# A change to a kernel

A Trainium2 kernel in raw Bass. Each change is traced through the code before it is run; then its result is given, and at the end why.

## The inputs

From the reference program:

~~~python
kernel_name = 'mk_prb_d1_jaxref_r4_ad87c6'
~~~

The reference program's inputs, by name, type and shape:

~~~text
L0_attn_x: float32 [2, 2048, 256]
L0_attn_slope_rate: float32 [8, 1, 1]
L0_attn_qkvu_w: float32 [1024, 256]
L0_attn_qkvu_b: float32 [1024]
L0_attn_out_w: float32 [256, 256]
L0_attn_out_b: float32 [256]
L0_attn_theta: float32 [8, 1, 32]
L0_ffn_w_router: float32 [256, 8]
L0_ffn_w1: float32 [8, 256, 1024]
L0_ffn_b1: float32 [8, 1024]
L0_ffn_w2: float32 [8, 1024, 256]
L0_ffn_b2: float32 [8, 256]
~~~

## The kernel

This version passes the check below. Parts that the changes do not touch are left out, as marked.

~~~python
from contextlib import ExitStack
import numpy as np
import concourse.bass as bass
from concourse import mybir
F32 = mybir.dt.float32
F16 = mybir.dt.float16
BF16 = mybir.dt.bfloat16
I32 = mybir.dt.int32
U32 = mybir.dt.uint32
ALU = mybir.AluOpType
ACT = mybir.ActivationFunctionType
AX = mybir.AxisListType
P = 128
BATCH, SEQ, D = 2, 2048, 256
HEADS, HD = 8, 32
EXPERTS, FF = 8, 1024
KC = D // P
CHUNKS = SEQ // P
TILES = BATCH * CHUNKS
FC = FF // P
SORTED = TILES + EXPERTS - 1
ROW = D + 2
NOBODY = 1 << 20
LN_EPS = 1e-5
RMS_EPS = 1e-6
TWO_PI_A = 6.28125
TWO_PI_B = float(2 * np.pi - TWO_PI_A)
ROUND = 1.5 * 2.0 ** 23
PI_IN = 3.1415925
WPIECE = 2048
PIECES = 2 * EXPERTS
KV, RT, Q, U = 0, 512, 520, 776
PCOLS = 4 * D + EXPERTS
XS = 256.0
SLOT = 1792
V_AT, X_AT, COS_AT, SIN_AT, STATE_AT = 512, 768, 1024, 1280, 1536
DISPATCH_STEP = 4
assert TILES == 2 * CHUNKS
PIECE_STEP = {k: min(-(-(k + 1) * WPIECE // SLOT), CHUNKS) + 1 for k in range(PIECES - 2)}
def rows_of(step):
    return range(2 * (step - DISPATCH_STEP), 2 * (step - DISPATCH_STEP) + 2)
def pieces_of(b, step):
    return [k for k in PIECE_STEP if b == BATCH - 1 and PIECE_STEP[k] == step]
PEEL = 6
MOE_PEEL = 7
MOE_ROWS = 8
PADS = SORTED - TILES
def need(engine, sem, count):
    if not isinstance(count, int) or count > 0:
        engine.wait_ge(sem, count)
def live(t, n):
    return not isinstance(t, int) or 0 <= t < n
def steps(eng, n, lead, lag, step):
    pairs = (n - lead - PEEL) // 2
    for t in range(-lead, PEEL):
        step(t, t & 1)
    with eng.Fori(0, pairs) as k:
        step(k * 2 + PEEL, 0)
        step(k * 2 + PEEL + 1, 1)
    for t in range(PEEL + 2 * pairs, n + lag):
        step(t, t & 1)
# ... lines 62 to 74 left out
def view(t, off, cols):
    return t[:, bass.ds(off, cols)]
def build(nc, x, slope, wqkvu, bqkvu, wout, bout, theta, wexp, b1, b2, out, xn_d, sorted_d):
    ctx = ExitStack()
    with ctx:
        def sb(name, cols, dt=F32):
            return ctx.enter_context(nc.sbuf_tensor(name, [P, cols], dt))
        region = sb("region", PIECES * WPIECE)
        at = [0]
        def part(cols):
            at[0] += cols
            return region[:, at[0] - cols:at[0]]
# ... lines 87 to 96 left out
        def state(c):
            return region[:, bass.ds(c * SLOT + STATE_AT, D)]
# ... lines 99 to 160 left out
        ps = [ctx.enter_context(nc.psum_tensor(f"bank{i}", [P, 512], F32)) for i in range(8)]
        xT_bank, kv_bank, lg_bank = (ps[0], ps[5]), (ps[1], ps[6]), (ps[2], ps[7])
        S = {}
        for n in """theta_in const_in wp_in xn_ready xT_psum xhi_ready xlo_ready kv_psum k_act v_ready lg_ready rope_k kT_psum kT_ready
            k_now v_now state_psum state_ready stat var_ready rstd_ready pad_set pad_out q_psum q_act rope_q qT_psum
            q_moved s_psum s_masked w_part w_ready u_psum o_psum o_moved z_ready ms_psum ms_ready rms_ready xb_ready
            y_psum y_ready gp_const angle tab sines mask_part rows bias_t bias_in es_ready
            route_a pad_step route_act route_pe route_b disp_tag ssq_ready tot_ready scale_step scale_ready hi_ready lo_ready
            b_late b1_sum b1_tot xt_psum moe_xhi moe_xlo h_rows_psum h_rows_ready h_psum h_ready hhi_ready hlo_ready ye_psum y_summed ye_ready
            ids_ready""".split():
            S[n] = ctx.enter_context(nc.semaphore(n))
        for n, k in (("x_in", 2), ("xn_out", 2), ("row_out", 2), ("disp_in", 4), ("disp_out", 4), ("w_in", 3),
                     ("xs_in", MOE_ROWS), ("ye_out", 4)):
            S[n] = [ctx.enter_context(nc.semaphore(f"{n}{i}")) for i in range(k)]
        block = ctx.enter_context(nc.Block())
        def piece_in(k):
            return spare[:, :] if k % 3 == 2 else stg[:, (k % 3) * WPIECE:(k % 3 + 1) * WPIECE]
        def piece_parts(k):
            p = region[:, k * WPIECE:(k + 1) * WPIECE].bitcast(F16)
            return p[:, 0:WPIECE], p[:, WPIECE:2 * WPIECE]
        @block.sync
        def _(sp):
            sp.dma_start(stg[:, 0:2 * PCOLS], wqkvu).then_inc(S["wp_in"], 16)
            def load_x(b, i, par):
                if live(i, CHUNKS):
                    g = b * CHUNKS + i
                    need(sp, S["x_in"][par], 8 * (g - par))
                    if b:
                        sp.wait_ge(S["row_out"][par], 8 * (i - par) + 16)
                    sp.dma_start(view(xy, i * D, D), x[bass.ds(g * P, P), :]).then_inc(S["x_in"][par], 16)
            def load_piece(k):
                if k == 2:
                    sp.wait_ge(S["route_b"], 3)
                sp.wait_ge(S["lo_ready"], max(k - 1, 1))
                sp.wait_ge(S["hi_ready"], max(k - 1, 1))
                sp.dma_start(piece_in(k), wexp[:, k * WPIECE:(k + 1) * WPIECE]).then_inc(S["w_in"][k % 3], 16)
            for b in range(BATCH):
                def step_a(t, par, b=b):
                    if not (b and isinstance(t, int) and t < 0):
                        load_x(b, t + 4, par)
                    if live(t, CHUNKS):
                        g = b * CHUNKS + t
                        sp.wait_ge(S["xn_ready"], g + 1)
                        sp.dma_start(xn_d[bass.ds(g * P, P), :], xn[:, par * D:(par + 1) * D]).then_inc(S["xn_out"][par], 16)
                steps(sp, CHUNKS, 4, 0, step_a)
                def step_b(t, par, b=b):
# ... lines 207 to 209 left out
                    if live(i, CHUNKS):
                        g = b * CHUNKS + i
                        need(sp, S["o_psum"], g)
                        sp.dma_start(v_now, view(ring, i * SLOT + V_AT, D)).then_inc(S["v_now"], 16)
                    for k in pieces_of(b, t - 2):
                        if k + 3 < PIECES:
                            load_piece(k + 3)
                    i = t - 4
                    if live(i, CHUNKS):
                        g = b * CHUNKS + i
                        sp.wait_ge(S["y_ready"], g + 1)
                        need(sp, S["row_out"][par], 8 * (g - par))
                        sp.dma_start(out[bass.ds(g * P, P), :], view(xy, i * D, D)).then_inc(S["row_out"][par], 16)
                    if live(t, CHUNKS):
                        g = b * CHUNKS + t
                        need(sp, S["s_psum"], 2 * g)
                        sp.wait_ge(S["kT_ready"], (b + 1) * CHUNKS)
                        sp.dma_start(kT_now, view(ring, t * SLOT, 512)).then_inc(S["k_now"], 16)
                sp.wait_ge(S["v_ready"], (b + 1) * CHUNKS)
                if b < BATCH - 1:
                    steps(sp, CHUNKS, 0, 4, step_b)
                else:
                    load_piece(0)
                    load_piece(1)
                    for t in range(CHUNKS + 4):
                        step_b(t, t & 1)
                        if t == DISPATCH_STEP:
                            load_piece(2)
            for slot in range(4):
                sp.wait_ge(S["disp_out"][slot], 16 * TILES // 4)
            sp.wait_ge(S["pad_out"], 16 * PADS)
            for q in range(2):
                sp.wait_ge(S["row_out"][q], 8 * TILES)
            def load_sorted(t, slot):
                need(sp, S["ye_ready"], t - 6)
                need(sp, S["ids_ready"], t - 6)
                sp.dma_start(moe_rows[slot], sorted_d[bass.ds(t * P, P), :]).then_inc(S["xs_in"][slot], 16)
            moe_steps(sp, 0, load_sorted)
        @block.gpsimd
        def _(gp):
            K = S["gp_const"]
            gp.iota(ini[:, 0:CHUNKS], [[P, CHUNKS]], base=0, channel_multiplier=1).then_inc(K, 1)
            gp.wait_ge(K, 1)
            gp.tensor_copy(pos0[:, :], ini[:, 0:CHUNKS]).then_inc(K, 1)
            gp.memset(halfpi[:, :], float(np.pi / 2)).then_inc(K, 1)
            gp.memset(ident[:, :], 0.0).then_inc(K, 1)
            gp.memset(ones[:, :], 1.0).then_inc(K, 1)
            gp.memset(neghalf[:, :], -0.5).then_inc(K, 1)
            gp.wait_ge(K, 6)
            gp.affine_select(out=ident[:, :], in_=ident[:, :], compare_op=ALU.not_equal, fill=1.0,
                             base=0, pattern=[[-1, P]], channel_multiplier=1).then_inc(K, 1)
            gp.affine_select(out=upper[:, :], in_=ones[:, :], compare_op=ALU.is_gt, fill=0.0,
                             base=0, pattern=[[1, P]], channel_multiplier=-1).then_inc(K, 1)
            gp.wait_ge(K, 8)
            gp.memset(slots[:, :, STATE_AT:STATE_AT + D], 0.0).then_inc(K, 1)
            B = S["bias_t"]
            gp.memset(bias_p[:, :], 0.0).then_inc(B, 1)
            gp.wait_ge(S["bias_in"], 16)
            gp.tensor_copy(bias_part[0], bias_f).then_inc(B, 1)
            gp.wait_ge(B, 2)
            gp.tensor_tensor(bias_f, bias_f, bias_part[0], ALU.subtract).then_inc(B, 1)
            gp.wait_ge(B, 3)
            gp.tensor_copy(bias_part[1], bias_f).then_inc(B, 1)
            gp.wait_ge(B, 4)
            gp.tensor_tensor(bias_f, bias_f, bias_part[1], ALU.subtract).then_inc(B, 1)
            gp.wait_ge(B, 5)
            gp.tensor_copy(bias_part[2], bias_f).then_inc(B, 1)
            gp.wait_ge(S["ssq_ready"], 1)
            gp.partition_all_reduce(tot[:, PIECES:PIECES + 1], ssq[:, PIECES:PIECES + 1], P, bass.bass_isa.ReduceOp.add).then_inc(S["tot_ready"], 1)
            def angles(c):
                gp.tensor_scalar(view(ring, c * SLOT + SIN_AT, D), theta_row, view(pos0, c, 1), None, ALU.mult).then_inc(S["angle"], 1)
            gp.wait_ge(S["theta_in"], 16)
            angles(0)
            def deviation(b, t, par):
                g = b * CHUNKS + t
                need(gp, S["xn_ready"], g - 1)
                gp.wait_ge(S["var_ready"], g + 1)
                gp.tensor_tensor(rstd[:, par:par + 1], vare[:, par:par + 1], neghalf[:, :], ALU.pow).then_inc(S["rstd_ready"], 1)
            deviation(0, 0, 0)
            deviation(0, 1, 1)
            angles(1)
            for t in range(2, CHUNKS):
                deviation(0, t, t & 1)
                angles(t)
            gp.memset(qbd[:, :], 0.0).then_inc(K, 1)
            gp.iota(tag[:, :].bitcast(I32).rearrange("p (t c) -> p t c", c=2)[:, :, 1:2], [[P, TILES], [0, 1]], base=0,
                    channel_multiplier=1).then_inc(K, 1)
            gp.iota(ini[:, :], [[P, SORTED]], base=0, channel_multiplier=0).then_inc(K, 1)
            gp.wait_ge(K, 12)
            gp.tensor_copy(starts[:, :], ini[:, :]).then_inc(K, 1)
            gp.memset(pad_row[:, D:D + 1], 0.0).then_inc(S["pad_set"], 1)
            gp.memset(pad_row[:, D + 1:D + 2].bitcast(I32), NOBODY).then_inc(S["pad_set"], 1)
            gp.wait_ge(S["b1_sum"], 2)
            gp.partition_all_reduce(hsc[:, 8:16], hsc[:, 0:8], P, bass.bass_isa.ReduceOp.add).then_inc(S["b1_tot"], 1)
            def sum_piece(k):
                gp.wait_ge(S["ssq_ready"], k + 2)
                gp.partition_all_reduce(tot[:, k:k + 1], ssq[:, k:k + 1], P, bass.bass_isa.ReduceOp.add).then_inc(S["tot_ready"], 1)
            for b in range(BATCH):
                if b:
                    for t in range(4):
                        deviation(b, t, t & 1)
                    with gp.Fori(0, (CHUNKS - 4) // 2) as k:
                        deviation(b, k * 2 + 4, 0)
                        deviation(b, k * 2 + 5, 1)
                def step_b(t, par, b=b):
                    for k in pieces_of(b, t - 1):
                        sum_piece(k)
                    i = t - 1
                    if live(i, CHUNKS):
                        g = b * CHUNKS + i
                        w = w_now[:, (1 - par) * D:(2 - par) * D]
                        need(gp, S["o_psum"], g - 1)
                        need(gp, S["w_ready"], g)
                        gp.tensor_tensor(w, final_state, state(i + 1),
                                         ALU.subtract).then_inc(S["w_part"], 1)
                        gp.tensor_tensor(w_term, state(i), es_row[:, :], ALU.mult).then_inc(S["w_part"], 1)
                        gp.wait_ge(S["w_part"], 2 * g + 2)
                        gp.tensor_tensor(w, w, w_term, ALU.add).then_inc(S["w_ready"], 1)
                    if live(t, CHUNKS):
                        gp.tensor_tensor(view(xy, t * D, D), view(xy, t * D, D), bout_row, ALU.add).then_inc(S["xb_ready"], 1)
                    i = t - 3
                    if live(i, CHUNKS):
                        g = b * CHUNKS + i
                        q = 1 - par
                        need(gp, S["y_ready"], g - 1)
                        gp.wait_ge(S["ms_ready"], g + 1)
                        gp.tensor_tensor(rms[:, q:q + 1], mse[:, q:q + 1], neghalf[:, :], ALU.pow).then_inc(S["rms_ready"], 1)
                    if b == BATCH - 1 and t >= DISPATCH_STEP:
                        for r in rows_of(t):
                            dst = row_bufs[r % 4]
                            gp.wait_ge(S["disp_in"][r % 4], 16 * (r // 4 + 1))
                            gp.tensor_copy(dst[:, D:D + 2].bitcast(U32), tag[:, 2 * r:2 * r + 2].bitcast(U32)).then_inc(S["disp_tag"], 1)
                            gp.wait_ge(S["disp_tag"], r + 1)
                            gp.indirect_dma_start(sorted_d[:, :], bass.IndirectOffsetOnAxis(ap=posi[:, r:r + 1], axis=0),
                                                  dst, None).then_inc(S["disp_out"][r % 4], 16)
                        n = t - DISPATCH_STEP
                        if n < PADS:
                            gp.wait_ge(S["pad_set"], 2)
                            gp.indirect_dma_start(sorted_d[:, :], bass.IndirectOffsetOnAxis(ap=pad_posi[:, n:n + 1], axis=0),
                                                  pad_row[:, :], None).then_inc(S["pad_out"], 16)
                gp.wait_ge(S["state_ready"], 2 * (b + 1) * CHUNKS)
                gp.wait_ge(S["rows"], 2)
                gp.wait_ge(S["const_in"], 64)
                if b < BATCH - 1:
                    steps(gp, CHUNKS, 0, 3, step_b)
                else:
                    for t in range(CHUNKS + DISPATCH_STEP):
                        if t == DISPATCH_STEP:
                            gp.wait_ge(S["route_b"], 3)
                        if t == CHUNKS + DISPATCH_STEP - 1:
                            for k in range(PIECES - 2, PIECES):
                                sum_piece(k)
                        step_b(t, t & 1)
            for q in range(2):
                gp.wait_ge(S["row_out"][q], 8 * TILES)
            last_row = gp.to_reg(TILES * P - 1)
            for t in range(SORTED):
                slot = t % 4
                gp.wait_ge(S["ye_ready"], t + 1)
                gp.wait_ge(S["ids_ready"], t + 1)
                gp.indirect_dma_start(out[:, :], bass.IndirectOffsetOnAxis(ap=ids[:, slot:slot + 1], axis=0),
                                      moe_y[slot], None, bounds_check=last_row, oob_is_err=False,
                                      compute_op=ALU.add).then_inc(S["ye_out"][slot], 16)
            for slot in range(4):
                gp.wait_ge(S["ye_out"][slot], 16 * len(range(slot, SORTED, 4)))
        @block.scalar
        def _(act):
            C = S["const_in"]
            act.dma_start(theta_row, theta[0:1, :].broadcast_to([P, D])).then_inc(S["theta_in"], 16)
            act.dma_start(bias_f, bqkvu).then_inc(S["bias_in"], 16)
            act.dma_start(slope_bc[:, :], slope[0:1, :].broadcast_to([P, HEADS])).then_inc(C, 16)
            act.dma_start(wo_sb, wout).then_inc(C, 16)
            act.dma_start(bout_row, bout[0:1, :].broadcast_to([P, D])).then_inc(C, 16)
            act.dma_start(b1_cols[:, :], b1).then_inc(C, 16)
            act.wait_ge(C, 64)
            act.activation(es[:, :], slope_bc[:, :], ACT.Exp).then_inc(S["es_ready"], 1)
            act.wait_ge(S["es_ready"], 1)
            act.activation(hsc[:, 0:EXPERTS], es[:, :], ACT.Silu).then_inc(S["es_ready"], 1)
            act.wait_ge(S["wp_in"], 16)
            act.activation(w_hi, stg[:, 0:2 * PCOLS], ACT.Square, accum_out=ssq[:, PIECES:PIECES + 1]).then_inc(S["ssq_ready"], 1)
            act.wait_ge(S["bias_t"], 6)
            for q in range(3):
                act.dma_start(bias_p[32 * q:32 * q + 1, :], bias_part[q]).then_inc(S["bias_in"], 16)
            act.wait_ge(S["scale_ready"], 1)
            act.activation(w_hi, stg[:, 0:2 * PCOLS], ACT.Copy, scale=scale[:, PIECES:PIECES + 1]).then_inc(S["hi_ready"], 1)
            act.wait_ge(S["gp_const"], 3)
            def sines(c, par):
                r, size = angle_now[par], size_now[par]
                act.wait_ge(S["tab"], 5 * c + 5)
                act.activation(size, r, ACT.Abs).then_inc(S["sines"], 1)
                act.wait_ge(S["sines"], 3 * c + 1)
                act.activation(view(ring, c * SLOT + SIN_AT, D), r, ACT.Sin).then_inc(S["sines"], 1)
                act.activation(view(ring, c * SLOT + COS_AT, D), size, ACT.Sin, scale=-1.0, bias=halfpi[:, 0:1]).then_inc(S["sines"], 1)
            def square_piece(k):
                act.wait_ge(S["w_in"][k % 3], 16 * (k // 3 + 1))
                act.activation(piece_parts(k)[0], piece_in(k), ACT.Square,
                               accum_out=ssq[:, k:k + 1]).then_inc(S["ssq_ready"], 1)
            def high_piece(k):
                act.wait_ge(S["scale_ready"], k + 3)
                act.activation(piece_parts(k)[0], piece_in(k), ACT.Copy,
                               scale=scale[:, k:k + 1]).then_inc(S["hi_ready"], 1)
            for b in range(BATCH):
                def step_a(t, par, b=b):
                    if live(t, CHUNKS):
                        g = b * CHUNKS + t
                        act.wait_ge(S["xT_psum"], g + 1)
                        act.activation(view(ring, t * SLOT + X_AT, P).bitcast(F16), xT_bank[par][:, 0:D], ACT.Copy,
                                       scale=XS).then_inc(S["xhi_ready"], 1)
                    i = t - 1
                    if b == 0 and live(i, CHUNKS):
                        sines(i, 1 - par)
                    if live(i, CHUNKS):
                        g = b * CHUNKS + i
                        q = 1 - par
                        act.wait_ge(S["kv_psum"], g + 1)
                        need(act, S["rope_k"], 2 * (g - 1))
                        act.activation(act_k[:, q * D:(q + 1) * D], kv_bank[q][:, 0:D], ACT.Silu, scale=inv_p[:, :]).then_inc(S["k_act"], 1)
                        act.activation(view(ring, i * SLOT + V_AT, D), kv_bank[q][:, D:2 * D], ACT.Copy, scale=inv_p[:, :]).then_inc(S["v_ready"], 1)
                        act.activation(view(logits, g * EXPERTS, EXPERTS), lg_bank[q][:, 0:EXPERTS],
                                       ACT.Copy, scale=inv_p[:, :]).then_inc(S["lg_ready"], 1)
                    i = t - 2
                    if live(i, CHUNKS):
                        g = b * CHUNKS + i
                        act.wait_ge(S["kT_psum"], g + 1)
                        act.activation(view(ring, i * SLOT, 512), ps[3][:, :], ACT.Copy).then_inc(S["kT_ready"], 1)
                if b:
                    act.wait_ge(S["s_psum"], 2 * b * CHUNKS)
                    act.wait_ge(S["o_psum"], b * CHUNKS)
                    act.wait_ge(S["rope_q"], 2 * b * CHUNKS)
                else:
                    act.wait_ge(S["scale_ready"], 2)
                steps(act, CHUNKS, 0, 2, step_a)
                def step_b(t, par, b=b):
                    i = t - 1
                    if live(i, CHUNKS):
                        g = b * CHUNKS + i
                        q = 1 - par
                        act.wait_ge(S["qT_psum"], g + 1)
                        need(act, S["s_psum"], 2 * g)
                        for h in range(2):
                            act.activation(qbd[64 * h:64 * h + 64, :].rearrange("p (a h n) -> p a h n", a=4, h=2)[:, :, h, :],
                                           ps[0][64 * h:64 * h + 64, :].rearrange("p (a n) -> p a n", a=4),
                                           ACT.Copy).then_inc(S["q_moved"], 1)
                        need(act, S["o_psum"], g - 1)
                        act.activation(qT[:, q * 512:(q + 1) * 512], ps[0][:, :], ACT.Copy).then_inc(S["q_moved"], 1)
                    if live(t, CHUNKS):
                        g = b * CHUNKS + t
                        act.wait_ge(S["q_psum"], g + 1)
                        need(act, S["rope_q"], 2 * (g - 1))
                        act.activation(act_k[:, par * D:(par + 1) * D], ps[1 + par][:, 0:D], ACT.Silu, scale=inv_p[:, :]).then_inc(S["q_act"], 1)
                    for k in pieces_of(b, t - 1):
                        high_piece(k)
                    i = t - 2
                    if live(i, CHUNKS):
                        g = b * CHUNKS + i
                        act.wait_ge(S["o_psum"], g + 1)
                        need(act, S["z_ready"], 2 * g)
                        act.activation(oT, ps[5][:, 0:D], ACT.Copy).then_inc(S["o_moved"], 1)
                        need(act, S["ms_psum"], g)
                        act.activation(osq, ps[5][:, 0:D], ACT.Square).then_inc(S["o_moved"], 1)
                    for k in pieces_of(b, t):
                        act.wait_ge(S["o_psum"], b * CHUNKS + t - 1)
                        square_piece(k)
                    if b == BATCH - 1 and t >= DISPATCH_STEP - 1:
                        for r in rows_of(t + 1):
                            need(act, S["disp_out"][r % 4], 16 * (r // 4))
                            act.dma_start(row_bufs[r % 4][:, 0:D], xn_d[r * P:(r + 1) * P, :]).then_inc(S["disp_in"][r % 4], 16)
                act.wait_ge(S["rope_k"], 2 * (b + 1) * CHUNKS)
                act.wait_ge(S["gp_const"], 10)
# ... lines 479 to 524 left out
        def _(dve):
            v = nc.vector
            T = S["tab"]
            def first_statistics(b):
                for t in range(2):
                    statistics(b, t, t)
                    dve.wait_ge(S["stat"], 2 * (b * CHUNKS + t) + 1)
                    variance(b, t, t)
# ... lines 533 to 550 left out
            E = S["scale_step"]
            count = [0]
            def chain(ins):
                count[0] += 1
                ins.then_inc(E, 1)
                dve.wait_ge(E, count[0])
            def power(total, e, up, down, done=None):
                chain(v.tensor_scalar(e, total.bitcast(I32), 23, None, ALU.logical_shift_right))
                chain(v.tensor_scalar(e, e, 3.0, None, ALU.add))
                chain(v.tensor_scalar(e, e, 1, None, ALU.logical_shift_right))
                chain(v.tensor_scalar(up.bitcast(I32), e, -1.0, 206.0, ALU.mult, ALU.add))
                chain(v.tensor_scalar(up.bitcast(I32), up.bitcast(I32), 23, None, ALU.logical_shift_left))
                chain(v.tensor_scalar(e, e, 48.0, None, ALU.add))
                last = v.tensor_scalar(down.bitcast(I32), e, 23, None, ALU.logical_shift_left)
                if done is None:
                    chain(last)
                else:
                    last.then_inc(done, 1)
            def routing(part):
                A, F = S["route_a"], S["pad_step"]
                def cols(a, n):
                    return spare[:, a:a + n]
                def by_tile(ap):
                    return ap.rearrange("p (t e) -> p t e", e=EXPERTS)
                def per_tile(ap):
                    return ap.rearrange("p (t a) -> p t a", a=1).broadcast_to([P, TILES, EXPERTS])
                TE = TILES * EXPERTS
# ... lines 578 to 584 left out
                L = by_tile(logits[:, :])
# ... lines 586 to 624 left out
                if part == 2:
# ... lines 626 to 646 left out
                    dve.wait_ge(A, 22)
                    v.tensor_scalar(exp_of[:, :], passed, float(EXPERTS - 1), None, ALU.min).then_inc(S["route_b"], 1)
                if part == 3:
                    v.tensor_tensor_scan(till, one[:, 0:EXPERTS], count_f, 0.0, ALU.mult, ALU.add).then_inc(F, 1)
# ... lines 651 to 666 left out
                    dve.wait_ge(F, 8)
                    v.tensor_copy(pad_posi[:, :], pad_sum[:, 0:PADS]).then_inc(S["route_b"], 1)
                    dve.wait_ge(S["route_act"], 1)
                    v.reduce_sum(red, by_tile(ex), AX.X).then_inc(A, 1)
                    dve.wait_ge(A, 23)
                    v.reciprocal(tag[:, 0::2], red).then_inc(S["route_b"], 1)
            def statistics(b, t, par):
                g = b * CHUNKS + t
                dve.wait_ge(S["x_in"][par], 8 * (g - par) + 16)
                v.bn_stats(st6[:, 6 * par:6 * par + 6], view(xy, t * D, D)).then_inc(S["stat"], 1)
            def variance(b, t, par):
                g = b * CHUNKS + t
                v.bn_aggr(mv[:, 2 * par:2 * par + 2], st6[:, 6 * par:6 * par + 6]).then_inc(S["stat"], 1)
                dve.wait_ge(S["stat"], 2 * g + 2)
                need(dve, S["rstd_ready"], g - 1)
                v.tensor_scalar(vare[:, par:par + 1], mv[:, 2 * par + 1:2 * par + 2], LN_EPS, None, ALU.add).then_inc(S["var_ready"], 1)
            def rope(src, dst, c, done):
                d4 = dst.rearrange("p (h s d) -> p h s d", h=HEADS, s=2)
                s3 = src.rearrange("p (h d) -> p h d", d=HD)
                for n, at_col in enumerate((COS_AT, SIN_AT)):
                    v.tensor_tensor(d4[:, :, n, :], s3, view(ring, c * SLOT + at_col, D).rearrange("p (h d) -> p h d", d=HD),
                                    ALU.mult).then_inc(done, 1)
            dve.wait_ge(S["tot_ready"], 1)
            pr = slice(PIECES, PIECES + 1)
            power(tot[:, pr], expo[:, pr], scale[:, pr], inv[:, pr])
            v.tensor_scalar(inv_p[:, :], inv[:, pr], 1.0 / XS, None, ALU.mult).then_inc(S["scale_ready"], 1)
            dve.wait_ge(S["gp_const"], 9)
            v.tensor_scalar(ones_s[:, :], ones[:, :], scale[:, pr], XS, ALU.mult, ALU.mult).then_inc(S["scale_ready"], 1)
            first_statistics(0)
            M = S["mask_part"]
            dve.wait_ge(S["es_ready"], 1)
            v.tensor_tensor(zT[:, 0:P], upper[:, :], ident[:, :], ALU.add).then_inc(M, 1)
            v.tensor_scalar(slope_bc[:, :], es[:, :], -1.0, None, ALU.add).then_inc(M, 1)
            dve.wait_ge(M, 2)
            for h in range(HEADS):
                ins = v.tensor_scalar(mask[:, h * P:(h + 1) * P], zT[:, 0:P], slope_bc[:, h:h + 1], 1.0, ALU.mult, ALU.add)
            ins.then_inc(S["rows"], 1)
            v.tensor_copy(es_row[:, :].rearrange("p (h d) -> p h d", d=HD),
                          es[:, :].rearrange("p (h a) -> p h a", a=1).broadcast_to([P, HEADS, HD])).then_inc(S["rows"], 1)
            dve.wait_ge(S["rows"], 2)
            dve.wait_ge(S["const_in"], 64)
            dve.wait_ge(S["es_ready"], 2)
            b1_tot, h_tot, h_up, h_down, s1, s2 = (hsc[:, a * 8:(a + 1) * 8] for a in range(1, 7))
            chain(v.tensor_tensor(b1_sq, b1_cols[:, :], b1_cols[:, :], ALU.mult))
            v.reduce_sum(hsc[:, 0:8], b1_sq.rearrange("p (e f) -> p e f", f=FC), AX.X).then_inc(S["b1_sum"], 2)
            dve.wait_ge(S["hi_ready"], 1)
            v.scalar_tensor_tensor(w_lo, stg[:, 0:2 * PCOLS], scale[:, pr], w_hi, ALU.mult, ALU.subtract).then_inc(S["lo_ready"], 1)
            def scale_piece(k):
                dve.wait_ge(S["tot_ready"], k + 2)
                power(tot[:, k:k + 1], expo[:, k:k + 1], scale[:, k:k + 1], inv[:, k:k + 1], S["scale_ready"])
            def low_piece(k):
                hi, lo = piece_parts(k)
                dve.wait_ge(S["hi_ready"], k + 2)
                v.scalar_tensor_tensor(lo, piece_in(k), scale[:, k:k + 1], hi,
                                       ALU.mult, ALU.subtract).then_inc(S["lo_ready"], 1)
            for b in range(BATCH):
                def step_a(t, par, b=b):
                    i = t + 2
                    measured = live(i, CHUNKS) and not (isinstance(t, int) and i < 2)
                    tables = b == 0 and live(t, CHUNKS)
                    if measured:
                        statistics(b, i, par)
                    if tables:
                        reduce_angles(0, t, par)
                    if measured:
                        dve.wait_ge(S["stat"], 2 * (b * CHUNKS + i) + 1)
                    i = t + 1
                    if live(i, CHUNKS):
                        g = b * CHUNKS + i
                        q = 1 - par
                        dve.wait_ge(S["rstd_ready"], g + 1)
                        need(dve, S["xT_psum"], g - 1)
                        need(dve, S["xn_out"][q], 8 * (g - q))
                        v.tensor_scalar(xn[:, q * D:(q + 1) * D], view(xy, i * D, D), mv[:, 2 * q:2 * q + 1], rstd[:, q:q + 1],
                                        ALU.subtract, ALU.mult).then_inc(S["xn_ready"], 1)
                    if measured:
                        variance(b, t + 2, par)
                    if tables:
                        reduce_angles(1, t, par)
                    if live(t, CHUNKS):
                        g = b * CHUNKS + t
                        xh = view(ring, t * SLOT + X_AT, D).bitcast(F16)
                        dve.wait_ge(S["xhi_ready"], g + 1)
                        v.scalar_tensor_tensor(xh[:, D:2 * D], xT_bank[par][:, 0:D], XS, xh[:, 0:D],
                                               ALU.mult, ALU.subtract).then_inc(S["xlo_ready"], 1)
                    if tables:
                        reduce_angles(2, t, par)
                    i = t - 1
                    if live(i, CHUNKS):
                        g = b * CHUNKS + i
                        q = 1 - par
                        dve.wait_ge(S["k_act"], g + 1)
                        need(dve, S["state_psum"], g - 1)
                        if b == 0:
                            dve.wait_ge(S["sines"], 3 * i + 3)
                        rope(act_k[:, q * D:(q + 1) * D], rot[:, q * 512:(q + 1) * 512], i, S["rope_k"])
                    if tables:
                        reduce_angles(3, t, par)
                    i = t - 2
                    if live(i, CHUNKS):
                        g = b * CHUNKS + i
                        dve.wait_ge(S["state_psum"], g + 1)
                        need(dve, S["state_ready"], 2 * g)
                        for h in range(2):
                            lo, hi = 64 * h, 64 * h + 64
                            one = ps[4][lo:hi, :].rearrange("p (g a c) -> p g a c", g=2, a=4)[:, :, 0:4:3, 32 * h:32 * h + 32]
                            before = region[lo:hi, bass.ds(i * SLOT + STATE_AT, D)].rearrange("p (g a c) -> p g a c", g=2, a=2)[:, :, :, 32 * h:32 * h + 32]
                            after = region[lo:hi, bass.ds((i + 1) * SLOT + STATE_AT, D)].rearrange("p (g a c) -> p g a c", g=2, a=2)[:, :, :, 32 * h:32 * h + 32]
                            v.tensor_tensor(after, one, before, ALU.add).then_inc(S["state_ready"], 1)
                    if tables:
                        reduce_angles(4, t, par)
                if b:
                    dve.wait_ge(S["w_ready"], b * CHUNKS)
                    dve.wait_ge(S["qT_psum"], b * CHUNKS)
                    dve.wait_ge(S["o_psum"], b * CHUNKS)
                steps(dve, CHUNKS, 2, 2, step_a)
                def step_b(t, par, b=b):
                    i = t - 3
                    if live(i, CHUNKS):
                        g = b * CHUNKS + i
                        q = 1 - par
                        dve.wait_ge(S["ms_psum"], g + 1)
                        need(dve, S["rms_ready"], g - 1)
                        v.tensor_scalar(mse[:, q:q + 1], ps[6][:, D:D + 1], 1.0 / D, RMS_EPS, ALU.mult, ALU.add).then_inc(S["ms_ready"], 1)
                    i = t - 2
                    if live(i, CHUNKS):
                        g = b * CHUNKS + i
                        need(dve, S["o_psum"], g - 1)
                        for n in range(2):
                            dve.wait_ge(S["s_psum"], 2 * g + n + 1)
                            v.tensor_tensor(masked[:, par * 1024 + n * 512:par * 1024 + (n + 1) * 512], ps[3 + n][:, :],
                                            mask[:, n * 512:(n + 1) * 512], ALU.mult).then_inc(S["s_masked"], 1)
                    for k in pieces_of(b, t - 1):
                        scale_piece(k)
                    if live(t, CHUNKS):
                        g = b * CHUNKS + t
                        dve.wait_ge(S["q_act"], g + 1)
                        need(dve, S["qT_psum"], g - 1)
                        rope(act_k[:, par * D:(par + 1) * D], rot[:, par * 512:(par + 1) * 512], t, S["rope_q"])
                    i = t - 2
                    if live(i, CHUNKS):
                        g = b * CHUNKS + i
                        dve.wait_ge(S["o_moved"], 2 * g + 1)
                        dve.wait_ge(S["u_psum"], g + 1)
                        need(dve, S["y_psum"], g)
                        for n in range(KC):
                            v.scalar_tensor_tensor(zT[:, n * P:(n + 1) * P], ps[6][:, n * P:(n + 1) * P],
                                                   inv_p[:, :], oT[:, n * P:(n + 1) * P],
                                                   ALU.mult, ALU.mult).then_inc(S["z_ready"], 1)
                    i = t - 3
                    if live(i, CHUNKS):
                        g = b * CHUNKS + i
                        q = 1 - par
                        dve.wait_ge(S["y_psum"], g + 1)
                        dve.wait_ge(S["rms_ready"], g + 1)
                        dve.wait_ge(S["xb_ready"], g + 1)
                        row = view(xy, i * D, D)
                        v.scalar_tensor_tensor(row, ps[7][:, 0:D], rms[:, q:q + 1], row, ALU.mult, ALU.add).then_inc(S["y_ready"], 1)
                    if b < BATCH - 1 and isinstance(t, int) and t == CHUNKS + 1:
                        first_statistics(b + 1)
                    for k in pieces_of(b, t - 1):
                        low_piece(k)
                dve.wait_ge(S["state_psum"], (b + 1) * CHUNKS)
                if b < BATCH - 1:
                    steps(dve, CHUNKS, 0, 3, step_b)
                else:
                    for t in range(CHUNKS + 3):
                        step_b(t, t & 1)
                        for part in {0: (0,), 2: (1,), 3: (2, 3)}.get(t, ()):
                            routing(part)
            dve.wait_ge(S["o_psum"], TILES)
            for k in range(PIECES - 2, PIECES):
                scale_piece(k)
            h_e = expo[:, 0:EXPERTS]
            dve.wait_ge(S["b1_tot"], 1)
            chain(v.scalar_tensor_tensor(h_tot, tot[:, 0:PIECES:2], float(D), b1_tot, ALU.mult, ALU.add))
            chain(v.tensor_scalar(h_tot, h_tot, 2.0, None, ALU.mult))
            power(h_tot, h_e, h_up, h_down)
            chain(v.tensor_tensor(s1, inv[:, 0:PIECES:2], h_up, ALU.mult))
            chain(v.tensor_scalar(s1, s1, 1.0 / XS, None, ALU.mult))
            chain(v.tensor_tensor(s2, inv[:, 1:PIECES:2], h_down, ALU.mult))
            b3 = b1_cols[:, :].rearrange("p (e f) -> p e f", f=FC)
            chain(v.tensor_tensor(b3, b3, h_up.rearrange("p (e a) -> p e a", a=1).broadcast_to([P, EXPERTS, FC]), ALU.mult))
            for k in range(PIECES - 2, PIECES):
                low_piece(k)
            dve.wait_ge(S["b_late"], 16)
            expert = {}
            def load_expert(i, slot):
                expert[slot] = nc.vector.value_load(exp_of[0:1, bass.ds(i, 1)], min_val=0, max_val=EXPERTS - 1)
            def begin(t, m):
                for d in (1, 2, 3, 4):
                    load_expert(t - d, (m - d) % MOE_ROWS)
            def step(t, m):
                i = t - 4
                if live(i, SORTED):
                    e, k, r = expert[(m - 4) % MOE_ROWS], m % 4, (m - 4) % MOE_ROWS
                    dve.wait_ge(S["ye_psum"], i + 1)
                    need(dve, S["ye_ready"], i)
                    v.scalar_tensor_tensor(moe_s, ps[3 + m % 2][:, 0:D], view(s2, e, 1), view(b2_rows, e * D, D),
                                           ALU.mult, ALU.add).then_inc(S["y_summed"], 1)
                    need(dve, S["ye_out"][k], 4 * (i - k))
                    v.tensor_copy(ids[:, k:k + 1], moe_rows[r][:, D + 1:D + 2].bitcast(U32)).then_inc(S["ids_ready"], 1)
                if live(t, SORTED):
                    dve.wait_ge(S["moe_xhi"], t + 1)
                    v.scalar_tensor_tensor(moe_x[m % 2][:, D:2 * D], ps[0][:, 0:D], XS, moe_x[m % 2][:, 0:D],
                                           ALU.mult, ALU.subtract).then_inc(S["moe_xlo"], 1)
                i = t - 2
                if live(i, SORTED):
                    e = expert[(m - 2) % MOE_ROWS]
                    hh = moe_hh[m % 2]
                    for n in range(2):
                        dve.wait_ge(S["h_psum"], 2 * i + n + 1)
                        need(dve, S["hlo_ready"], 2 * i)
                        bias = view(b1_cols, e * FC + 4 * n, 4).rearrange("p (f a) -> p f a", a=1).broadcast_to([P, 4, P])
                        v.scalar_tensor_tensor(moe_h[:, n * 512:(n + 1) * 512].rearrange("p (f n) -> p f n", f=4),
                                               ps[5 + n][:, :].rearrange("p (f n) -> p f n", f=4), view(s1, e, 1), bias,
                                               ALU.mult, ALU.add).then_inc(S["h_ready"], 1)
                    for n in range(2):
                        dve.wait_ge(S["hhi_ready"], 2 * i + n + 1)
                        v.scalar_tensor_tensor(hh[:, 1024 + n * 512:1024 + (n + 1) * 512], moe_h[:, n * 512:(n + 1) * 512], 0.0,
                                               hh[:, n * 512:(n + 1) * 512], ALU.max, ALU.subtract).then_inc(S["hlo_ready"], 1)
                if live(t, SORTED):
                    load_expert(t, m)
            moe_steps(dve, 4, step, begin)
        @block.tensor
        def _(pe):
            mm = nc.tensor.matmul
            pe.wait_ge(S["gp_const"], 8)
            pe.wait_ge(S["const_in"], 64)
            pe.wait_ge(S["bias_in"], 64)
            pe.wait_ge(S["scale_ready"], 2)
            pe.wait_ge(S["lo_ready"], 1)
            def split_mm(dst, pairs, first, last):
                n = 0
                for (sh, sl), (mh, ml) in pairs:
                    for s, m in ((sh, mh), (sl, mh), (sh, ml)):
                        ins = mm(dst, s, m, start=first and n == 0, stop=last and n == 3 * len(pairs) - 1)
                        n += 1
                return ins
            def xpair(off, k):
                x16 = view(ring, off, D).bitcast(F16)
                return x16[:, k * P:(k + 1) * P], x16[:, D + k * P:D + (k + 1) * P]
            def wpair(k, lo, cols):
                return w_hi[:, k * PCOLS + lo:k * PCOLS + lo + cols], w_lo[:, k * PCOLS + lo:k * PCOLS + lo + cols]
            for b in range(BATCH):
                def step_a(t, par, b=b):
                    if live(t, CHUNKS):
                        g = b * CHUNKS + t
                        pe.wait_ge(S["xn_ready"], g + 1)
                        need(pe, S["xlo_ready"], g - 1)
                        for k in range(KC):
                            ins = nc.tensor.transpose(xT_bank[par][:, k * P:(k + 1) * P], xn[:, par * D + k * P:par * D + (k + 1) * P], ident[:, :])
                        ins.then_inc(S["xT_psum"], 1)
                    i = t - 1
                    if live(i, CHUNKS):
                        g = b * CHUNKS + i
                        pe.wait_ge(S["xlo_ready"], g + 1)
                        need(pe, S["lg_ready"], g - 1)
                        kv, lg = kv_bank[1 - par], lg_bank[1 - par]
                        mm(kv[:, :], ones_s[:, :], bias_p[:, 0:512], start=True, stop=False)
                        split_mm(kv[:, :], [(xpair(i * SLOT + X_AT, k), wpair(k, KV, 512)) for k in range(KC)], False, True)
                        split_mm(lg[:, 0:EXPERTS], [(xpair(i * SLOT + X_AT, k), wpair(k, RT, EXPERTS)) for k in range(KC)],
                                 True, True).then_inc(S["kv_psum"], 1)
                    i = t - 2
                    if live(i, CHUNKS):
                        g = b * CHUNKS + i
                        pe.wait_ge(S["rope_k"], 2 * g + 2)
                        need(pe, S["kT_ready"], g)
                        for a in range(4):
                            ins = nc.tensor.transpose(ps[3][:, a * P:(a + 1) * P], rot[:, par * 512 + a * P:par * 512 + (a + 1) * P], ident[:, :])
                        ins.then_inc(S["kT_psum"], 1)
                        pe.wait_ge(S["v_ready"], g + 1)
                        need(pe, S["state_ready"], 2 * g)
                        for a in range(4):
                            ins = mm(ps[4][:, a * P:(a + 1) * P], rot[:, par * 512 + a * P:par * 512 + (a + 1) * P],
                                     view(ring, i * SLOT + V_AT + (a // 2) * P, P), start=True, stop=True)
                        ins.then_inc(S["state_psum"], 1)
                if b:
                    pe.wait_ge(S["q_moved"], 3 * b * CHUNKS)
                    pe.wait_ge(S["q_act"], b * CHUNKS)
                    pe.wait_ge(S["s_masked"], 2 * b * CHUNKS)
                    pe.wait_ge(S["o_moved"], 2 * b * CHUNKS)
                    pe.wait_ge(S["z_ready"], 2 * b * CHUNKS)
# ... lines 950 to 1039 left out
            def load_expert(i, slot):
                expert[slot] = nc.tensor.value_load(exp_of[0:1, bass.ds(i, 1)], min_val=0, max_val=EXPERTS - 1)
            def begin(t, m):
                for d in (1, 2, 3):
                    load_expert(t - d, (m - d) % MOE_ROWS)
# ... lines 1045 to 1090 left out
def kernel(**inputs):
# ... lines 1092 to 1098 left out
    def rows(w, chunks):
        return w.reshape(chunks, P, -1).transpose(1, 0, 2).reshape(P, -1)
# ... lines 1101 to 1112 left out
    args = [nc.dram_tensor(n, a.shape, mybir.dt.from_np(a.dtype), kind="ExternalInput").ap() for n, a in arrays.items()]
    out = nc.dram_tensor("out", (TILES * P, D), F32, kind="ExternalOutput").ap()
    xn_d = nc.dram_tensor("xn_rows", (TILES * P, D), F32).ap()
    sorted_d = nc.dram_tensor("sorted_rows", (SORTED * P, ROW), F32).ap()
# ... lines 1117 to 1120 left out
~~~

## The check

Each version is built for the chip and then run in the instruction-level simulator with its race detector on. The run must end, and the outputs must be finite and agree with the reference within bounds. A version can fail by a data race, a semaphore race, a deadlock, NaN or inf, wrong values, a read of memory that it has not written, or a refusal by the build. The simulator fills memory that was never written with NaN and refuses most reads of bytes that still belong to an earlier tile. The race detector takes semaphore waits and drains, with what follows from them, as order. Queue order serves between TensorE's matmuls and transposes, except in the row-tile case below; on another engine it does not order a compute instruction's write after an earlier compute instruction's read, whatever the distance. It also counts as data races, when nothing orders them, two engines on one PSUM bank and 32-partition quadrant, reads included; two matmuls from different row tiles of one tiling mode into one bank and quadrant; and two Pool instructions in which different Q7 cores both read or both write the same 16 partitions, the cores being counted from each operand's start partition. A wait on an engine's compute instruction covers its earlier compute instructions. Most reads of SBUF or PSUM bytes last written under another tensor's name are refused, padding included.

## Change 1, to the kernel above

~~~diff
--- before.py
+++ after.py
@@ -796,8 +796,6 @@
                             dve.wait_ge(S["s_psum"], 2 * g + n + 1)
                             v.tensor_tensor(masked[:, par * 1024 + n * 512:par * 1024 + (n + 1) * 512], ps[3 + n][:, :],
                                             mask[:, n * 512:(n + 1) * 512], ALU.mult).then_inc(S["s_masked"], 1)
-                    for k in pieces_of(b, t - 1):
-                        scale_piece(k)
                     if live(t, CHUNKS):
                         g = b * CHUNKS + t
                         dve.wait_ge(S["q_act"], g + 1)
@@ -826,6 +824,8 @@
                         first_statistics(b + 1)
                     for k in pieces_of(b, t - 1):
                         low_piece(k)
+                    for k in pieces_of(b, t):
+                        scale_piece(k)
                 dve.wait_ge(S["state_psum"], (b + 1) * CHUNKS)
                 if b < BATCH - 1:
                     steps(dve, CHUNKS, 0, 3, step_b)
~~~

### Trace

1. Hunk by hunk.
   - Hunk 1 removes, in the Vector `step_b`, the loop `for k in pieces_of(b, t - 1): scale_piece(k)` that stood between the masking and the query rope.
   - Hunk 2 adds `for k in pieces_of(b, t): scale_piece(k)` after `low_piece`, at the end of the step.
   - Touched: semaphores `tot_ready`, `scale_step`, `scale_ready`; columns k of `tot`, `expo`, `scale`, `inv`. No bank, shape or allocation changes.

2. When each piece is scaled. `PIECE_STEP[k] = min(ceil((k+1)*2048/1792), 16) + 1` gives k=0: 2+1=3; k=1: 3+1=4; k=6: 8+1=9; k=7: 10+1=11; k=13: 16+1=17. `pieces_of` is empty for b=0, so only b=1 matters, in its plain Python loop. Formerly piece k was scaled inside Vector step PIECE_STEP+1 (piece 0 in step 4, piece 13 in step 18). Now it is scaled at the end of step PIECE_STEP (piece 0 in step 3, piece 13 in step 17). The Vector loop is `range(CHUNKS + 3)`, steps 0..18, so none is dropped.

3. Operands and counts. `scale_piece(k)` opens with `dve.wait_ge(S["tot_ready"], k + 2)`. `tot_ready` gets one increment before the batches, from the `PIECES` column, and one per `sum_piece`. The value k+2 therefore means that `sum_piece(k)` has finished. Order among pieces is still ascending, so `count[0]` in `chain` and the `scale_ready` value k+3 still match. The instructions are the same ones as before, so operand legality is unchanged.

4. Consumers of the scale. `high_piece(k)` waits `scale_ready` k+3 in Activation step PIECE_STEP+1, and `low_piece(k)` waits `hi_ready` k+2 at the end of Vector step PIECE_STEP+1. In Vector step 4, `low_piece(0)` precedes `scale_piece(1)`, and `scale_piece(0)` ran a step before. Taken alone, this direction has no cycle.

5. Does the producer of `tot_ready` run without needing anything later on Vector? Take a middle piece first: k=6, step 9. Vector waits at the end of step 9 for `tot_ready` 8. That comes from Pool step 10, whose first lines are `for k in pieces_of(b, t - 1): sum_piece(k)`. Pool must first finish step 9. Its `ms_ready` wait there is for tile 6, given by Vector at the start of step 9; its `y_ready` need is g-1 = 21, reached by the row of tile 4 in Vector step 7. `disp_in` for rows 10 and 11 comes from Activation step 8. `sum_piece(6)` needs `ssq_ready` 8, from `square_piece(6)` in Activation step 9, which waits `o_psum` 24, i.e. tile 7, whose masking Vector does earlier in step 9. This middle trip closes on the code shown; the output-product matmuls are in omitted lines.

6. The first piece: k=0, step 3. Vector, at the end of `step_b(3, 1)`, waits `tot_ready` 2. `sum_piece(0)` sits in Pool `step_b(4, 0)`. Before that call the Pool loop has `if t == DISPATCH_STEP: gp.wait_ge(S["route_b"], 3)`, with `DISPATCH_STEP = 4`. Pool issues in program order, so `sum_piece(0)` comes after that wait. The question is who raises `route_b` to 3.

7. The printed `route_b` increments are on `exp_of` (part 2), on `pad_posi` (part 3) and on `reciprocal(tag[:, 0::2], red)` (part 3). The caller is `step_b(t, t & 1)` followed by `for part in {0: (0,), 2: (1,), 3: (2, 3)}.get(t, ()): routing(part)`. Parts 2 and 3 are emitted after `step_b(3)` returns, hence behind the new `scale_piece(0)` on Vector. Much of `routing` is left out, but the three printed increments account for the threshold of 3, and none of them can be reached.

8. The cycle: Vector at `tot_ready` >= 2 waits for Pool `sum_piece(0)`; Pool waits for `route_b` >= 3; `route_b` waits for Vector to reach `routing(2)` and `routing(3)`. Can anything else raise `tot_ready`? Its only other printed increment is the first one, already spent in the value 1, and the last-piece sums come at t=19. In the former order `scale_piece(0)` was in step 4, after both routing parts, so Pool was released first.

9. Remaining places. The Sync engine's `load_piece(2)` also waits `route_b` 3 and stalls as well, a consequence of the same cycle. Nothing moved touches memory before the stall, so no race or bad read precedes it.

10. Forecast: the certain fault is the cycle over piece 0 in batch 1. It is independent of timing and comes before any new access. The run should stop with Vector, Pool and then the others waiting for ever.

Verdict before the run: it deadlocks (chance of passing: 2 in 100).

### Result

The version deadlocked.

~~~text
DeadlockException: Deadlock detected!
simulate(): machine quiescent with 46 timeline(s) still parked — deadlock:
  core 0 I-1028: parked on SemWait { wait: SyncWait { sync_type: semaphore, id: 155, ant_name: Some("route_b"), wait_mode: sem_ge_imm, wait_value: Some(3), wait_reg: None }, receive_overhead_ns: 8 }
  core 0 I-2147: parked on SemWait { wait: SyncWait { sync_type: semaphore, id: 160, ant_name: Some("scale_ready"), wait_mode: sem_ge_imm, wait_value: Some(3), wait_reg: None }, receive_overhead_ns: 8 }
  core 0 I-4087: parked on SemWait { wait: SyncWait { sync_type: semaphore, id: 158, ant_name: Some("tot_ready"), wait_mode: sem_ge_imm, wait_value: Some(2), wait_reg: None }, receive_overhead_ns: 7 }
[cut]
~~~

## Trying a fix

Steps 6 to 8 found it: in the cut message I-1028 at `route_b` 3 fits the waits of Pool and Sync, I-4087 at `tot_ready` 2 is Vector's `scale_piece(0)`, I-2147 at `scale_ready` 3 is Activation's `high_piece(0)`. The scaling must follow `routing` in the same step.

~~~diff
--- before.py
+++ after.py
@@ -825,6 +825,4 @@
                     for k in pieces_of(b, t - 1):
                         low_piece(k)
-                    for k in pieces_of(b, t):
-                        scale_piece(k)
                 dve.wait_ge(S["state_psum"], (b + 1) * CHUNKS)
                 if b < BATCH - 1:
@@ -835,4 +833,6 @@
                         for part in {0: (0,), 2: (1,), 3: (2, 3)}.get(t, ()):
                             routing(part)
+                        for k in pieces_of(b, t):
+                            scale_piece(k)
             dve.wait_ge(S["o_psum"], TILES)
             for k in range(PIECES - 2, PIECES):
~~~

Parts 2 and 3 raise `route_b` to 3 before Vector waits for piece 0, so Pool can reach `sum_piece(0)`. Every piece is still scaled in step PIECE_STEP, in the same order and with the same counts. The remaining risk is a later cycle through the left-out tensor lines; but Vector's `z_ready` work in the same step already needs the output product that `square_piece` waits for, which makes one unlikely. Chance of passing: 93 in 100.

The patched version passed the check.

The run confirms that no cycle remains and that the two hunks pass together; neither ran alone, nor was the patched version run on a chip. The patch cures the fault and keeps the earlier scaling. It gives up only piece 0's scaling ahead of routing. "Every piece is still scaled in step PIECE_STEP" is false: `PIECE_STEP` covers pieces 0 to 13, and pieces 14 and 15 are scaled after the loop.

## Why change 1 failed

Each engine's stream issues in order, and this rule comes from the code: a wait holds back everything issued after it on its engine, so it cannot depend on an instruction that stands behind it. No other printed increment reaches either count of the cycle. The Trainium skill's hang-debugging page names an unsatisfiable set of semaphore waits as a cause of hangs, so a chip would hang too (not run).

The trace in hindsight. Steps 6 to 8 decided it, and they hold. The piece steps 3, 4, 9, 11 and 17 and the wait values were recounted and hold.

Step 9's "stalls as well" for `load_piece(2)` is unproved: the same Sync step first needs `o_psum` 19, whose Tensor lines are left out, so Sync may park there earlier. Step 5 and step 7 rest partly on left-out lines, as they say. The passing run of the patched version settles the doubt in step 5: the later pieces, still scaled at the end of step PIECE_STEP, close in the new order.

To carry over. When a blocking wait moves earlier on one engine, find the instruction that satisfies it, and check whether a wait ahead of that instruction on its own engine needs, directly or through further engines, something the first engine issues only after the moved wait. Do it for every trip that differs, the first among them, where one-time waits may stand.
